# A change to a kernel

A Trainium2 kernel in raw Bass. Each change is traced through the code before it is run; then its result is given, and at the end why.

## The inputs

The reference program's inputs, by name, type and shape:

~~~text
L0_attn_x: float32 [2, 1024, 128]
L0_attn_W_qkv: float32 [384, 128]
L0_attn_W_out: float32 [128, 128]
L0_ffn_W1: float32 [8, 128, 512]
L0_ffn_b1: float32 [8, 512]
L0_ffn_W2: float32 [8, 512, 128]
L0_ffn_b2: float32 [8, 128]
L0_c: float32 [2, 128]
L0_wmod: float32 [128, 768]
~~~

## The kernel

This version passes the check below. Parts that the changes do not touch are left out, as marked.

~~~python
from contextlib import ExitStack
import concourse.bass as bass
from concourse import mybir
F32 = mybir.dt.float32
F16 = mybir.dt.float16
I32 = mybir.dt.int32
ALU = mybir.AluOpType
ACT = mybir.ActivationFunctionType
AX = mybir.AxisListType
P = 128
B, L, E = 2, 1024, 128
HEADS = 16
D = E // HEADS
CHUNK = 32
HALF = 4
HALVES = L // (P * HALF)
STEPS = B * HALVES
TILES = B * L // P
CPT = P // CHUNK
CPH = HALF * CPT
HG = P // CHUNK
# ... lines 22 to 25 left out
EXPERTS = 8
FF = 512
FC = FF // P
SLOTS = TILES + EXPERTS - 1
PLACES = TILES
NO_PLACE = EXPERTS * PLACES
LN_EPS = 1e-5
SCALE = float(D) ** -0.5
RSQRT_SEED = float(0x5F3759DF)
W = HALF * P
def build(nc, x_d, wqkv_d, wout_d, w1_d, b1_d, w2_d, b2_d, c_d, wmod_d, out_d):
    rows_d = nc.dram_tensor("rows_x1_h2", (B * L, 2 * E), F32, kind="Internal").ap()
    with ExitStack() as ctx:
        def sb(name, shape, dtype=F32):
            return ctx.enter_context(nc.sbuf_tensor(name, [P, *shape], dtype))
        def sem(name):
            return ctx.enter_context(nc.semaphore(name))
        ps = ctx.enter_context(nc.psum_tensor("ps", [P, 8, 512], F32))
# ... lines 44 to 49 left out
        wmod = sb("wmod", [6 * E])
        c_rows = sb("c_rows", [P])
        c_t = sb("c_t", [B])
        silu = sb("silu", [B])
        silu_tmp = sb("silu_tmp", [B])
# ... lines 55 to 66 left out
        before = sb("before", [P], F16)
        ones = sb("ones", [P], F16)
        causal = sb("causal", [CHUNK])
        iota_row = sb("iota_row", [P])
# ... lines 71 to 78 left out
        head_mask = sb("head_mask", [HG])
        den_mask = sb("den_mask", [HG])
        def two(name, shape, dtype=F32):
            return [sb(f"{name}{h}", shape, dtype) for h in range(2)]
        def one(name, shape, dtype=F32):
            return [sb(name, shape, dtype)] * 2
        stats = sb("stats", [TILES, 6])
        mean_var = sb("mean_var", [TILES, 2])
        rstd = sb("rstd", [TILES])
        stats2 = sb("stats2", [HALF, 6])
        mean_var2 = sb("mean_var2", [HALF, 2])
        rstd2 = sb("rstd2", [HALF])
        var = sb("var", [TILES])
        rs_a = sb("rs_a", [TILES])
        rs_b = sb("rs_b", [TILES])
        xn = two("xn", [HALF, E])
# ... lines 95 to 101 left out
        q_hi = two("q_hi", [W], F16)
        q_lo = two("q_lo", [W], F16)
        k_hi = one("k_hi", [W], F16)
        k_lo = one("k_lo", [W], F16)
        kx_all = sb("kx_all", [2, 2, CPH, HG, CHUNK], F16)
        kx_hi = [kx_all[:, 0, h, :, :, :] for h in range(2)]
        kx_lo = [kx_all[:, 1, h, :, :, :] for h in range(2)]
        k_tok = two("k_tok", [HALF, P])
        v_tok = two("v_tok", [HALF, GROUPS, GW])
        vx_t = one("vx_t", [CPH, HG, CHUNK])
        vx = [arena[:, 2 * W + h * CPH * OW:2 * W + (h + 1) * CPH * OW]
              .rearrange("p (c g n) -> p c g n", c=CPH, g=GROUPS) for h in range(2)]
        attn = one("attn", [GROUPS, CPH, CHUNK])
# ... lines 115 to 118 left out
        state = two("state", [HALF + 1, OW])
        den = two("den", [HEADS])
# ... lines 121 to 146 stand in the diff
        tot_i = sb("tot_i", [EXPERTS], I32)
        tiles_of = sb("tiles_of", [EXPERTS])
        ends = two("ends", [EXPERTS])
# ... lines 150 to 154 left out
        slot_gi = sb("slot_gi", [SLOTS], I32)
        slot_gm = sb("slot_gm", [SLOTS], I32)
        pick = sb("pick", [SLOTS], F16)
# ... lines 158 to 160 left out
        src_i = sb("src_i", [SLOTS], I32)
        dst_f = sb("dst_f", [SLOTS])
        dst_i = sb("dst_i", [SLOTS], I32)
        second = sb("second", [SLOTS])
        first = sb("first", [SLOTS])
        got = arena[:, :].rearrange("p (n a e) -> p n a e", n=SLOTS, a=2)
        h_row = two("h_row", [E])
        h_col = two("h_col", [P])
# ... lines 169 to 187 left out
        setup_pe = sem("setup_pe")
        setup_act = sem("setup_act")
        setup_dve = sem("setup_dve")
# ... lines 191 to 207 left out
        pe_rank = sem("pe_rank")
        pe_perm = sem("pe_perm")
# ... lines 210 to 216 left out
        act_kx = sem("act_kx")
        act_vx = sem("act_vx")
        act_aT = sem("act_aT")
        act_rank = sem("act_rank")
# ... lines 221 to 224 left out
        dve_klo = sem("dve_klo")
# ... lines 226 to 230 left out
        dve_x1 = sem("dve_x1")
        dve_h2 = sem("dve_h2")
        dve_perm = sem("dve_perm")
        pool_oh = sem("pool_oh")
        pool_v = sem("pool_v")
        dve_oh = sem("dve_oh")
# ... lines 237 to 256 left out
        scattered = sem("scattered")
# ... lines 258 to 266 left out
        def _(sp):
            with nc.allow_non_contiguous_dma(reason="rows of experts"):
                sp.dma_start(x_all[:, 0:HALF, :], x_d[0:W, :].rearrange("(t p) e -> p t e", p=P)).then_inc(in_x0, 16)
                sp.dma_start(c_rows[0:B, :], c_d).then_inc(in_small, 16)
                sp.dma_start(wqkv[:, :, :], wqkv_d.rearrange("(g o) e -> o g e", o=P)).then_inc(in_small, 16)
                sp.dma_start(wmod[:, :], wmod_d).then_inc(in_small, 16)
# ... lines 273 to 285 left out
                for s in range(STEPS):
# ... lines 287 to 289 left out
                    sp.dma_start(rows_d[s * W:(s + 1) * W, :].rearrange("(t p) c -> p t c", p=P),
                                 rows[s % 2][:, :, :, :].rearrange("p t a e -> p t (a e)")).then_inc(rows_out, 16)
                sp.wait_ge(rows_out, 16 * STEPS)
        @block.gpsimd
        def _(pool):
# ... lines 295 to 306 left out
            g.iota(col_head[:, :, NUM:GW], pattern=[[HG, GROUPS], [1, HG]], base=0, channel_multiplier=0,
                   **imprecise)
            pool.drain()
            g.affine_select(out=ident[:, :], in_=ident[:, :], compare_op=ALU.not_equal, fill=1.0, base=0,
                            pattern=[[-1, P]], channel_multiplier=1)
            g.affine_select(out=before[:, :], in_=before[:, :], compare_op=ALU.is_gt, fill=0.0, base=0,
                            pattern=[[1, P]], channel_multiplier=-1)
            for k in range(HG):
                pool.drain()
                rows_k = causal[k * CHUNK:(k + 1) * CHUNK, :]
                g.affine_select(out=rows_k, in_=rows_k, compare_op=ALU.is_ge, fill=0.0, base=0,
                                pattern=[[1, CHUNK]], channel_multiplier=-1)
            pool.drain()
# ... lines 320 to 322 left out
            def floor(y, f, i, m):
                g.tensor_copy(i, y)
                pool.drain()
                g.tensor_copy(f, i)
                pool.drain()
                g.tensor_tensor(m, f, y, ALU.subtract)
                pool.drain()
                g.tensor_scalar(m, m, 0.0, None, ALU.is_gt)
                pool.drain()
                g.tensor_tensor(f, f, m, ALU.subtract)
                pool.drain()
            def rest(x, f, divisor, out, m):
                g.tensor_scalar(m, f, -float(divisor), None, ALU.mult)
                pool.drain()
                g.tensor_tensor(out, x, m, ALU.add)
# ... lines 338 to 344 stand in the diff
                pool.drain()
                g.tensor_scalar(k, k, -1.0, None, ALU.add)
                pool.drain()
                g.tensor_tensor(t, x, k, ALU.mult)
                pool.drain()
                floor(t, f, i, m)
                g.tensor_tensor(x, f, k, ALU.mult)
                pool.drain()
                g.tensor_scalar(t, x, 1.0 / EXPERTS, None, ALU.mult)
                pool.drain()
# ... lines 355 to 389 stand in the diff
                if s >= 2:
                    pool.wait_ge(pe_xT, s - 1)
                for j in range(HALF):
                    t = s * HALF + j
                    last = g.tensor_scalar(xn[s % 2][:, j, :], x_all[:, t, :], mean_var[:, t, 0:1], rstd[:, t:t + 1],
                                           ALU.subtract, ALU.mult)
                last.then_inc(pool_xn, 1)
            pool.wait_ge(in_x, 16)
# ... lines 398 to 408 stand in the diff
                place_of(c).then_inc(pool_v, 1)
            pool.wait_ge(rows_out, 16 * STEPS)
# ... lines 411 to 420 left out
            for n in range(SLOTS):
# ... lines 422 to 424 left out
                g.indirect_dma_start(out=out_d, out_offset=bass.IndirectOffsetOnAxis(ap=dst_i[:, n:n + 1], axis=0),
                                     in_=done[:, n, :], in_offset=None, bounds_check=B * L - 1, oob_is_err=False
# ... lines 427 to 429 left out
        def _(act):
            a = nc.scalar
            act.wait_ge(setup_pe, 1)
            a.activation(silu_tmp[:, :], ps[:, 0, 0:B], ACT.Exp, scale=-1.0)
            a.activation(c_t[:, :], ps[:, 0, 0:B], ACT.Copy).then_inc(setup_act, 1)
            a.activation(w_t[:, :], ps[:, 1, 0:3 * E], ACT.Copy)
            a.activation(wo_t[:, :], ps[:, 2, 0:E], ACT.Copy)
            a.activation(b1[:, 0:EXPERTS * FC], ps[:, 3, 0:EXPERTS * FC], ACT.Copy)
            a.activation(b1[:, EXPERTS * FC:], ps[:, 3, 0:FC], ACT.Copy).then_inc(setup_act, 1)
            act.wait_ge(dve_cols, 1)
            for u in TURNS:
                has_a, _, has_c = parts_of(u)
                s, h, b = u + 1, (u + 1) % 2, (u + 1) // HALVES
                c = u - 1
                if has_c:
# ... lines 445 to 447 left out
                    a.activation(a_t[0][:, :], ps[:, 6, :], ACT.Copy).then_inc(act_aT, 1)
                if has_a:
# ... lines 450 to 458 left out
                    if s:
                        act.wait_ge(dve_klo, s)
# ... lines 461 to 467 left out
                    for k in range(HG):
                        last = a.activation(vx_t[h][:, :, k, :], ps[:, 3, :].rearrange("p (c m) -> p c m", m=CHUNK),
                                            ACT.Copy, scale=head_mask[:, k:k + 1])
                    last.then_inc(act_vTx, 1)
                    act.wait_ge(dve_q, s + 1)
                    a.activation(q_hi[h][:, :], q_t[h][:, :], ACT.Copy).then_inc(act_qhi, 1)
                    act.wait_ge(dve_k, s + 1)
                    a.activation(k_hi[h][:, :], k_t[h][:, :], ACT.Copy).then_inc(act_khi, 1)
                    for n in range(2):
                        kv = ps[:, 2 + n, :].rearrange("p (t c) -> p t c", t=2)
                        two_tiles = slice(2 * n, 2 * n + 2)
# ... lines 479 to 482 left out
                        a.activation(k_tok[h][:, two_tiles, :], kv[:, :, 0:P], ACT.Relu)
                        for t in range(2):
# ... lines 485 to 499 stand in the diff
                    for f in range(CPH // 4):
                        act.wait_ge(pe_vx, s * CPT + f + 1)
                        a.activation(vx[h][:, 4 * f:4 * f + 4, :, 0:NUM].rearrange("p c g n -> p (c g) n"),
                                     ps[:, 2 + f % 2, :].rearrange("p (c n) -> p c n", n=NUM),
                                     ACT.Copy).then_inc(act_vx, 1)
            def stage_expert(n, k):
                expert = act.value_load(slot_gm[0:1, bass.ds(n, 1)], min_val=0, max_val=EXPERTS - 1)
                a.activation(b1_now[:, bass.ds(n, 1), :].rearrange("p a c -> p (a c)"),
                             b1[:, bass.ds(expert * FC, 2 * FC)], ACT.Copy)
                a.activation(b2_now[:, bass.ds(n, 1), :].rearrange("p a e -> p (a e)"),
                             b2_pair[:, bass.ds(expert, 1), :].rearrange("p a e -> p (a e)"), ACT.Copy)
                a.activation(w1_now[k][:, :, :], w1[:, bass.ds(expert, 2), :], ACT.Copy).then_inc(act_w1, 1)
            def row(n, k):
                a.activation(h_row[k][:, :], got[:, bass.ds(n, 1), 1, :].rearrange("p a e -> p (a e)"),
                             ACT.Copy).then_inc(act_row, 1)
            def column(k):
                a.activation(h_col[k][:, :], ps[:, 6 + k, 0:P], ACT.Copy).then_inc(act_hT, 1)
# ... lines 517 to 531 left out
            act.drain()
# ... lines 533 to 556 left out
        def _(dve):
            v = nc.vector
            order = dve.drain
            def statistics(src, stats_of, means):
                for j, x in enumerate(src):
                    v.bn_stats(out=stats_of[:, j, :], in_=x)
                order()
# ... lines 564 to 576 stand in the diff
                    order()
                    v.scalar_tensor_tensor(r, rb, 1.5, r, ALU.add, ALU.mult)
# ... lines 579 to 595 stand in the diff
            v.tensor_scalar(part_i2[:, 0:1], part_i[:, :], 3, None, ALU.logical_shift_right)
            v.tensor_scalar(part_i2[:, 1:2], part_i[:, :], 3, HG - 1, ALU.logical_shift_right, ALU.bitwise_and)
            v.tensor_scalar(part_i2[:, 2:3], part_i[:, :], 5, None, ALU.logical_shift_right)
            dve.wait_ge(setup_pe, 2)
            v.tensor_copy(col_sa[:, :], ps[:, 4, 0:B])
            v.tensor_scalar(col_ca1[:, :], ps[:, 4, B:2 * B], 1.0, None, ALU.add).then_inc(dve_cols, 1)
            order()
            v.tensor_copy(part_f2[:, :], part_i2[:, :])
            v.tensor_scalar(part_far[:, :], part_f[:, :], float(2 * B * L), None, ALU.add)
            order()
            v.tensor_scalar(den_mask[:, :], iota_row[:, 0:HG], part_f2[:, 2:3], None, ALU.is_equal)
            v.tensor_scalar(state_mask[:, :], col_head[:, :, :].rearrange("p g c -> p (g c)"), part_f2[:, 0:1],
                            SCALE, ALU.is_equal, ALU.mult)
            v.tensor_scalar(head_mask[:, :], iota_row[:, 0:HG], part_f2[:, 1:2], None, ALU.is_equal).then_inc(masks, 1)
            order()
            v.memset(table[:, :], 0.0)
            v.memset(earlier[:, 0, :], 0.0)
            for h in range(2):
                v.memset(v_tok[h][:, :, :, NUM:GW], 1.0)
                v.tensor_copy(vx[h][:, :, :, NUM:GW].rearrange("p c g n -> p (c g) n"),
                              den_mask[:, :].unsqueeze(1).broadcast_to([P, CPH * GROUPS, HG]))
            def make_gates():
                gate_raw = row_mod[:, :, 0:4:3, :]
                dve.wait_ge(setup_pe, 3)
# ... lines 620 to 622 left out
                for b in range(B):
                    v.scalar_tensor_tensor(gate_abs[:, b, :, :], gate_raw[:, b, :, :], -1.0, gate_raw[:, b, :, :],
                                           ALU.mult, ALU.max)
                    v.tensor_scalar(gate_sgn[:, b, :, :], gate_raw[:, b, :, :], 0.0, 2.0, ALU.is_ge, ALU.mult)
# ... lines 627 to 633 left out
                dve.wait_ge(setup_act, 2)
# ... lines 635 to 654 left out
            def divide(s, j):
# ... lines 656 to 660 left out
                v.reciprocal(rden[j % 2][:, :], den[j % 2][:, :])
                order()
                v.tensor_tensor(
                    heads_out[s % 2][:, j, :].rearrange("p (g k d) -> p g k d", g=GROUPS, k=HG),
                    o_ps[:, :, 0:NUM].rearrange("p g (k d) -> p g k d", k=HG),
                    rden[j % 2][:, :].rearrange("p (g k) -> p g k", g=GROUPS).unsqueeze(3)
                    .broadcast_to([P, GROUPS, HG, D]), ALU.mult).then_inc(dve_ao, 1)
            for u in TURNS:
                has_a, has_b, has_c = parts_of(u)
                s, h = u + 1, (u + 1) % 2
                c, hc = u - 1, (u - 1) % 2
                if has_b:
# ... lines 673 to 678 left out
                if has_c:
                    dve.wait_ge(pe_y, c + 1)
                    if c >= 2:
                        dve.wait_ge(rows_out, 16 * (c - 1))
                        dve.wait_ge(pool_oh, c - 1)
                    v.tensor_tensor(rows[hc][:, :, 0, :], ps[:, 7, :].rearrange("p (t e) -> p t e", e=E),
                                    x_all[:, c * HALF:(c + 1) * HALF, :], ALU.add).then_inc(dve_x1, 1)
                    order()
                    statistics([rows[hc][:, j, 0, :] for j in range(HALF)], stats2, mean_var2)
# ... lines 688 to 696 stand in the diff
                    statistics([x_all[:, t, :] for t in range(HALF, TILES)], stats[:, HALF:, :], mean_var[:, HALF:, :])
                if has_a:
                    dve.wait_ge(act_eq, s + 1)
                    v.scalar_tensor_tensor(q_t[h][:, :], e_q[h][:, :], 1.0, q_t[h][:, :], ALU.min,
                                           ALU.add).then_inc(dve_q, 1)
                    dve.wait_ge(act_ek, s + 1)
# ... lines 703 to 709 stand in the diff
                    for j in range(HALF):
                        v.scalar_tensor_tensor(xn2[:, j, :], rows[hc][:, j, 0, :], mean_var2[:, j, 0:1],
                                               row_cb1[:, b, :], ALU.subtract, ALU.mult)
                if has_b:
                    mask_sums(u, 2)
                if has_c:
                    if not has_b:
                        order()
                    for j in range(HALF):
                        last = v.scalar_tensor_tensor(rows[hc][:, j, 1, :], xn2[:, j, :], rstd2[:, j:j + 1],
                                                      row_mod[:, b, 1, :], ALU.mult, ALU.add)
                    last.then_inc(dve_h2, 1)
                if has_b:
                    mask_attention(u, 3)
                if has_a:
# ... lines 725 to 727 left out
                    v.tensor_tensor(k_lo[h][:, :], k_t[h][:, :], k_hi[h][:, :], ALU.subtract).then_inc(dve_klo, 1)
                if has_b:
                    mask_sums(u, 3)
                if has_a:
# ... lines 732 to 757 stand in the diff
            v.tensor_tensor(rt_m[1][:, :], rt_f[1][:, :], rt_t[1][:, :], ALU.is_gt)
# ... lines 759 to 777 stand in the diff
            order()
            v.tensor_copy(tiles_of[:, :], tot_i[:, :])
            v.tensor_copy(rt_i[1][:, :], rt_r[1][:, :])
# ... lines 781 to 802 stand in the diff
            v.tensor_tensor(passed[:, :, :], ends[0][:, :].unsqueeze(1).broadcast_to(all_s),
                            iota_row[:, 0:SLOTS].unsqueeze(2).broadcast_to(all_s), ALU.is_le)
            order()
            v.tensor_tensor(weighed[:, :, :], passed[:, :, :], tiles_of[:, :].unsqueeze(1).broadcast_to(all_s), ALU.mult)
            v.tensor_reduce(slot_g[:, :], passed[:, :, :], axis=AX.X, op=ALU.add)
            order()
            v.tensor_reduce(slot_b[:, :], weighed[:, :, :], axis=AX.X, op=ALU.add)
            v.tensor_copy(slot_gi[:, :], slot_g[:, :])
# ... lines 811 to 817 stand in the diff
            order()
            v.tensor_scalar(pick[:, :], slot_c[:, :], part_f[:, 0:1], None, ALU.is_equal).then_inc(dve_pick, 1)
# ... lines 820 to 825 left out
            v.tensor_scalar(first[:, :], tok_f[:, :], L + 0.5, None, ALU.is_lt)
# ... lines 827 to 840 left out
            def gate_of(n):
                v.tensor_scalar(gate_a[:, :], gates[:, 1, 1, :], second[:, bass.ds(n, 1)], None, ALU.mult)
                order()
                v.scalar_tensor_tensor(gate_b[:, :], gates[:, 0, 1, :], first[:, bass.ds(n, 1)], gate_a[:, :],
# ... lines 845 to 863 left out
        def _(pe):
            def mm(out, lhsT, rhs, start=True, stop=True, **k):
                return nc.tensor.matmul(out, lhsT, rhs, start=start, stop=stop, **k)
# ... lines 867 to 870 left out
            tr(ps[:, 0, 0:B], c_rows[0:B, :], B)
# ... lines 872 to 874 left out
            tr(ps[:, 3, 0:EXPERTS * FC], b1_rows[0:EXPERTS * FC, :], EXPERTS * FC).then_inc(setup_pe, 1)
            def chunk_attention(s, r):
                h, i = s % 2, GROUPS * s + r
# ... lines 878 to 884 stand in the diff
                for c in range(CPH):
                    o = ps[:, r % 2, c * CHUNK:(c + 1) * CHUNK]
                    cs = slice(c * CHUNK, (c + 1) * CHUNK)
                    hi = kx_hi[h][rp, c, :, :].rearrange("p k m -> p (k m)")
                    lo = kx_lo[h][rp, c, :, :].rearrange("p k m -> p (k m)")
                    mm(o, hi, q_hi[h][rp, cs], stop=False)
                    mm(o, hi, q_lo[h][rp, cs], start=False, stop=False)
                    last = mm(o, lo, q_hi[h][rp, cs], start=False)
                last.then_inc(pe_qk, 1)
            def chunk_sums(s, j):
# ... lines 895 to 899 left out
                for c in range(CPT):
                    n = (c + 1) * CHUNK
                    last = mm(ps[:, 4 + c // 2, (c % 2) * OW:(c % 2 + 1) * OW], k_tok[h][0:n, j, :],
                              v_tok[h][0:n, j, :, :].rearrange("p g c -> p (g c)"))
                last.then_inc(pe_ds, 1)
            def outputs(s, j):
                h, bank = s % 2, 6 + j % 2
# ... lines 907 to 910 left out
                if j >= 2:
                    pe.wait_ge(dve_ao, HALF * s + j - 1)
# ... lines 913 to 922 stand in the diff
                mm(ps[:, bank, 0:OW], q_t[h][:, j * P:(j + 1) * P], at_start, stop=False, skip_group_check=True)
                for c in range(1, CPT):
                    t = j * P + c * CHUNK
                    mm(ps[c * CHUNK:(c + 1) * CHUNK, bank, 0:OW], q_t[h][:, t:t + CHUNK],
                       part[h][:, j, c - 1, :], start=False, stop=False, skip_group_check=True)
                for c in range(CPT):
                    for r in range(GROUPS):
                        last = mm(ps[c * CHUNK:(c + 1) * CHUNK, bank, r * GW:(r + 1) * GW],
# ... lines 931 to 951 stand in the diff
                    j = 2 * n + t
                    last = mm(ps[:, 2 + n, t * 256:t * 256 + 256], h_t[s % 2][:, j * P:(j + 1) * P], w_t[:, E:])
                last.then_inc(pe_kv, 1)
            for u in TURNS:
                has_a, has_b, has_c = parts_of(u)
                s, h = u + 1, (u + 1) % 2
                c = u - 1
                if has_b:
                    chunk_attention(u, 0)
                if has_c:
# ... lines 962 to 965 left out
                if has_b:
                    chunk_sums(u, 0)
                if has_c:
                    pe.wait_ge(act_aT, c + 1)
# ... lines 970 to 975 stand in the diff
                        pe.wait_ge(dve_xn, 1)
                    else:
                        pe.wait_ge(pool_xn, s)
                        pe.wait_ge(act_vx, CPT * s - 1)
# ... lines 980 to 990 stand in the diff
                    pe.wait_ge(act_h, s + 1)
                    if s:
                        pe.wait_ge(act_vx, CPT * s)
                    mm(ps[:, 3, :], w_t[:, 0:E], h_t[h][:, :]).then_inc(pe_q, 1)
                if has_b:
                    chunk_sums(u, 1)
                if has_a:
                    mm(ps[:, 2, :], w_t[:, E:2 * E], h_t[h][:, :]).then_inc(pe_k, 1)
                if has_b:
                    chunk_attention(u, 2)
                if has_a:
                    pe.wait_ge(act_eq, s + 1)
                    mm(ps[:, 3, :], w_t[:, 2 * E:], h_t[h][:, :]).then_inc(pe_vT, 1)
                if has_b:
# ... lines 1005 to 1008 left out
                if has_b:
# ... lines 1010 to 1013 left out
                if u < 0:
                    pe.wait_ge(setup_dve, 2)
                    for b in range(B):
                        last = mm(ps[:, 6 + b, :], silu_bc[:, b, :], wmod[:, 2 * E:])
# ... lines 1018 to 1029 stand in the diff
                            pe.wait_ge(act_vt, 2 * s + f + 1)
                        else:
                            pe.wait_ge(act_vx, s * CPT + f - 1)
                        for i in range(4):
                            last = tr(ps[:, 2 + f % 2, i * P:(i + 1) * P],
                                      vx_t[h][:, 4 * f + i, :, :].rearrange("p k m -> p (k m)"))
                        last.then_inc(pe_vx, 1)
# ... lines 1037 to 1049 stand in the diff
                tr(ps[:, 6 + k, 0:P], h_row[k][:, :]).then_inc(pe_hT, 1)
            def hidden(k):
                for x in range(2):
                    for c in range(FC):
                        last = mm(ps[:, 2 * k + x, c * P:(c + 1) * P], w1_now[k][:, x, c * P:(c + 1) * P], h_col[k][:, :])
                    last.then_inc(pe_w1, 1)
            def second_layer(k, x, expert):
                for c in range(FC):
                    last = mm(ps[:, 4 + k, 0:E], hid[k][:, x, c, :],
# ... lines 1059 to 1113 left out
    out = nc.dram_tensor("out_rows", (B * L, E), F32, kind="ExternalOutput").ap()
# ... lines 1115 to 1117 left out
~~~

## The check

Each version is built for the chip and then run in the instruction-level simulator with its race detector on. The run must end, and the outputs must be finite and agree with the reference within bounds. A version can fail by a data race, a semaphore race, a deadlock, NaN or inf, wrong values, a read of memory that it has not written, or a refusal by the build. The simulator fills memory that was never written with NaN and refuses most reads of bytes that still belong to an earlier tile.

## Change 1, to the kernel above

~~~diff
--- before.py
+++ after.py
@@ -121,26 +121,27 @@
         rden = two("rden", [HEADS])
         heads_out = one("heads_out", [HALF, E])
         a_t = one("a_t", [W])
-        rows = two("rows", [HALF, 2, E])
+        rows_all = sb("rows", [2, HALF, 2, E])
+        rows = [rows_all[:, k, :, :, :] for k in range(2)]
         xn2 = sb("xn2", [HALF, E])
         gate_abs = xn2[:, :, :].rearrange("p (b k) e -> p b k e", b=B)
         gate_sgn = a_t[0][:, :].rearrange("p (b k e) -> p b k e", b=B, k=2)
-        rt_s = two("rt_s", [HALF])
-        rt_t = two("rt_t", [HALF])
-        rt_i = two("rt_i", [HALF], I32)
-        rt_f = two("rt_f", [HALF])
-        rt_m = two("rt_m", [HALF])
-        rt_g = two("rt_g", [HALF])
-        rt_r = two("rt_r", [HALF])
-        rt_k = two("rt_k", [HALF])
-        rt_i2 = two("rt_i2", [HALF], I32)
-        rt_i3 = two("rt_i3", [HALF], I32)
-        onehot = two("onehot", [HALF, EXPERTS], F16)
-        earlier = sb("earlier", [STEPS, EXPERTS], F16)
+        rt_s = two("rt_s", [2 * HALF])
+        rt_t = two("rt_t", [2 * HALF])
+        rt_i = two("rt_i", [2 * HALF], I32)
+        rt_f = two("rt_f", [2 * HALF])
+        rt_m = two("rt_m", [2 * HALF])
+        rt_g = sb("rt_g", [TILES])
+        rt_r = two("rt_r", [2 * HALF])
+        rt_k = two("rt_k", [2 * HALF])
+        rt_i2 = sb("rt_i2", [2 * HALF], I32)
+        rt_i3 = sb("rt_i3", [2 * HALF], I32)
+        onehot = sb("onehot", [TILES, EXPERTS], F16)
+        earlier = sb("earlier", [STEPS - 1, EXPERTS], F16)
         rank_sb = sb("rank_sb", [HALF, EXPERTS])
-        rank8 = two("rank8", [HALF, EXPERTS])
-        oh_place = two("oh_place", [HALF, P], F16)
-        oh_token = two("oh_token", [HALF, P], F16)
+        rank8 = two("rank8", [2 * HALF, EXPERTS])
+        oh_place = two("oh_place", [2 * HALF, P], F16)
+        oh_token = two("oh_token", [2 * HALF, P], F16)
         table = sb("table", [P])
         table16 = sb("table16", [P], F16)
         total = sb("total", [EXPERTS])
@@ -338,7 +339,8 @@
                 pool.drain()
             def expert_of(c):
                 h2 = rows[c % 2][:, :, 1, :]
-                x, t, i, f, m, k = (buf[0][:, :] for buf in (rt_s, rt_t, rt_i, rt_f, rt_m, rt_g))
+                x, t, i, f, m = (buf[0][:, 0:HALF] for buf in (rt_s, rt_t, rt_i, rt_f, rt_m))
+                k = rt_g[:, c * HALF:(c + 1) * HALF]
                 g.tensor_tensor(x, h2[:, :, 0], h2[:, :, 1], ALU.add)
                 pool.drain()
                 g.tensor_scalar(k, x, 0.0, 2.0, ALU.is_ge, ALU.mult)
@@ -355,35 +357,36 @@
                 floor(t, f, i, m)
                 rest(x, f, EXPERTS, k, m)
                 for j in range(HALF):
-                    g.tensor_scalar(onehot[0][:, j, :], iota_row[:, 0:EXPERTS], k[:, j:j + 1], None, ALU.is_equal)
+                    g.tensor_scalar(onehot[:, c * HALF + j, :], iota_row[:, 0:EXPERTS], k[:, j:j + 1], None, ALU.is_equal)
                 pool.drain()
                 for j in range(HALF):
                     last = g.tensor_tensor(earlier[:, c + 1, :], earlier[:, c if j == 0 else c + 1, :],
-                                           onehot[0][:, j, :], ALU.add)
+                                           onehot[:, c * HALF + j, :], ALU.add)
                     if j < HALF - 1:
                         pool.drain()
                 return last
             def place_of(c):
-                x, t, i, f, m = (buf[0][:, :] for buf in (rt_r, rt_t, rt_i, rt_f, rt_m))
-                g.tensor_tensor(rank8[0][:, :, :], rank_sb[:, :, :], onehot[0][:, :, :], ALU.mult)
+                x, t, i, f, m, k = (buf[0][:, 0:HALF] for buf in (rt_r, rt_t, rt_i, rt_f, rt_m, rt_k))
+                tiles, r8 = slice(c * HALF, (c + 1) * HALF), rank8[0][:, 0:HALF, :]
+                g.tensor_tensor(r8, rank_sb[:, :, :], onehot[:, tiles, :], ALU.mult)
                 pool.drain()
                 for n in (EXPERTS // 2, EXPERTS // 4):
-                    g.tensor_tensor(rank8[0][:, :, 0:n], rank8[0][:, :, 0:n], rank8[0][:, :, n:2 * n], ALU.add)
+                    g.tensor_tensor(r8[:, :, 0:n], r8[:, :, 0:n], r8[:, :, n:2 * n], ALU.add)
                     pool.drain()
-                g.tensor_tensor(x, rank8[0][:, :, 0], rank8[0][:, :, 1], ALU.add)
+                g.tensor_tensor(x, r8[:, :, 0], r8[:, :, 1], ALU.add)
                 pool.drain()
                 g.tensor_scalar(t, x, 1.0 / P, None, ALU.mult)
                 pool.drain()
                 floor(t, f, i, m)
                 rest(x, f, P, t, m)
-                g.tensor_scalar(rt_k[0][:, :], rt_g[0][:, :], float(PLACES), None, ALU.mult)
-                pool.drain()
-                g.tensor_tensor(rt_k[0][:, :], rt_k[0][:, :], f, ALU.add)
+                g.tensor_scalar(k, rt_g[:, tiles], float(PLACES), None, ALU.mult)
+                pool.drain()
+                g.tensor_tensor(k, k, f, ALU.add)
                 pool.drain()
                 for j in range(HALF):
                     tile = c * HALF + j
                     g.tensor_scalar(oh_place[0][:, j, :], iota_row[:, :], t[:, j:j + 1], None, ALU.is_equal)
-                    last = g.tensor_scalar(oh_token[0][:, j, :], iota_row[:, :], rt_k[0][:, j:j + 1],
+                    last = g.tensor_scalar(oh_token[0][:, j, :], iota_row[:, :], k[:, j:j + 1],
                                            token1[:, tile:tile + 1], ALU.is_equal, ALU.mult)
                 return last
             def norm_x(s):
@@ -398,11 +401,12 @@
             pool.wait_ge(dve_stats, 1)
             norm_x(1)
             norm_x(2)
-            for c in range(STEPS - 1):
+            for c in range(STEPS - 2):
                 pool.wait_ge(dve_h2, c + 1)
                 expert_of(c).then_inc(pool_oh, 1)
                 if c == 0:
                     norm_x(3)
+            for c in range(STEPS - 2):
                 pool.wait_ge(act_rank, c + 1)
                 if c:
                     pool.wait_ge(pe_perm, c)
@@ -485,15 +489,17 @@
                             last = a.activation(v_tok[h][:, 2 * n + t, :, 0:NUM],
                                                 kv[:, t, P:].rearrange("p (g c) -> p g c", g=GROUPS), ACT.Copy)
                         last.then_inc(act_vt, 1)
-                    act.wait_ge(dve_klo, s + 1)
-                    for k in range(HG):
-                        last = a.activation(kx_lo[h][:, :, k, :], k_lo[h][:, :].rearrange("p (c m) -> p c m", m=CHUNK),
-                                            ACT.Copy, scale=head_mask[:, k:k + 1])
-                    last.then_inc(act_kx, 1)
-                if has_c and c < STEPS - 1:
-                    act.wait_ge(pe_rank, c + 1)
-                    if c:
-                        act.wait_ge(pool_v, c)
+                    if s:
+                        act.wait_ge(dve_klo, s + 1)
+                        for k in range(HG):
+                            last = a.activation(kx_lo[h][:, :, k, :],
+                                                k_lo[h][:, :].rearrange("p (c m) -> p c m", m=CHUNK),
+                                                ACT.Copy, scale=head_mask[:, k:k + 1])
+                        last.then_inc(act_kx, 1)
+                if u >= 2 and u - 2 < STEPS - 2:
+                    act.wait_ge(pe_rank, u - 1)
+                    if u > 2:
+                        act.wait_ge(pool_v, u - 2)
                     a.activation(rank_sb[:, :, :].rearrange("p t e -> p (t e)"), ps[:, 6, 0:HALF * EXPERTS],
                                  ACT.Copy).then_inc(act_rank, 1)
                 if has_a:
@@ -564,13 +570,14 @@
                 for j in range(len(src)):
                     v.bn_aggr(out=means[:, j, :], in_=stats_of[:, j, :])
                 order()
-            def root(means, root_of, n):
-                r, x, ra, rb = root_of[:, 0:n], var[:, 0:n], rs_a[:, 0:n], rs_b[:, 0:n]
-                v.tensor_scalar(x, means[:, 0:n, 1], LN_EPS, None, ALU.add)
+            def root_seed(means, r, x):
+                v.tensor_scalar(x, means[:, :, 1], LN_EPS, None, ALU.add)
                 order()
                 v.tensor_scalar(r.bitcast(I32), x.bitcast(I32), -0.5, RSQRT_SEED, ALU.mult, ALU.add)
                 order()
-                for _ in range(3):
+            def root_steps(r, x, steps):
+                ra, rb = rs_a[:, 0:x.shape[1]], rs_b[:, 0:x.shape[1]]
+                for _ in range(steps):
                     v.scalar_tensor_tensor(ra, r, -0.5, x, ALU.mult, ALU.mult)
                     order()
                     v.tensor_tensor(rb, ra, r, ALU.mult)
@@ -579,17 +586,18 @@
                     order()
             dve.wait_ge(in_x0, 16)
             statistics([x_all[:, j, :] for j in range(HALF)], stats, mean_var)
-            root(mean_var, rstd, HALF)
+            root_seed(mean_var[:, 0:HALF, :], rstd[:, 0:HALF], var[:, 0:HALF])
+            root_steps(rstd[:, 0:HALF], var[:, 0:HALF], 3)
+            dve.wait_ge(setup_act, 1)
+            v.tensor_scalar(silu_tmp[:, :], silu_tmp[:, :], 1.0, None, ALU.add)
+            order()
+            v.reciprocal(silu[:, :], silu_tmp[:, :])
+            order()
+            v.tensor_tensor(silu[:, :], silu[:, :], c_t[:, :], ALU.mult).then_inc(setup_dve, 1)
             for j in range(HALF):
                 last = v.tensor_scalar(xn[0][:, j, :], x_all[:, j, :], mean_var[:, j, 0:1], rstd[:, j:j + 1],
                                        ALU.subtract, ALU.mult)
             last.then_inc(dve_xn, 1)
-            dve.wait_ge(setup_act, 1)
-            v.tensor_scalar(silu_tmp[:, :], silu_tmp[:, :], 1.0, None, ALU.add)
-            order()
-            v.reciprocal(silu[:, :], silu_tmp[:, :])
-            order()
-            v.tensor_tensor(silu[:, :], silu[:, :], c_t[:, :], ALU.mult).then_inc(setup_dve, 1)
             order()
             v.tensor_copy(silu_bc[:, :, :], silu[:, :].unsqueeze(2).broadcast_to([P, B, P])).then_inc(setup_dve, 1)
             dve.wait_ge(const, 1)
@@ -688,9 +696,14 @@
                 if has_b:
                     mask_attention(u, 1)
                 if has_c:
-                    root(mean_var2, rstd2, HALF)
+                    root_seed(mean_var2[:, :, :], rstd2[:, :], var[:, 0:HALF])
+                    root_steps(rstd2[:, :], var[:, 0:HALF], 1)
                 if has_b:
                     mask_sums(u, 1)
+                    order()
+                if has_c:
+                    root_steps(rstd2[:, :], var[:, 0:HALF], 2)
+                if has_b:
                     mask_attention(u, 2)
                 if u < 0:
                     dve.wait_ge(in_x, 16)
@@ -703,7 +716,8 @@
                     v.scalar_tensor_tensor(k_t[h][:, :], e_k[h][:, :], 1.0, k_t[h][:, :], ALU.min,
                                            ALU.add).then_inc(dve_k, 1)
                 if u < 0:
-                    root(mean_var[:, HALF:, :], rstd[:, HALF:], TILES - HALF)
+                    root_seed(mean_var[:, HALF:, :], rstd[:, HALF:], var[:, HALF:])
+                    root_steps(rstd[:, HALF:], var[:, HALF:], 3)
                     v.memset(den[0][:, :], 0.0).then_inc(dve_stats, 1)
                 if has_c:
                     b = c // HALVES
@@ -732,26 +746,33 @@
                     for k in range(HG):
                         last = v.tensor_scalar(kx_hi[h][:, :, k, :], k_hi[h][:, :].rearrange("p (c m) -> p c m", m=CHUNK),
                                                head_mask[:, k:k + 1], None, ALU.mult)
+                    if s == 0:
+                        order()
+                        for k in range(HG):
+                            last = v.tensor_scalar(kx_lo[h][:, :, k, :],
+                                                   k_lo[h][:, :].rearrange("p (c m) -> p c m", m=CHUNK),
+                                                   head_mask[:, k:k + 1], None, ALU.mult)
                     last.then_inc(dve_kx, 1)
                     for n in range(2):
                         two_tiles = slice(2 * n, 2 * n + 2)
                         dve.wait_ge(act_vt, 2 * s + n + 1)
                         v.scalar_tensor_tensor(k_tok[h][:, two_tiles, :], e_kt[h][:, two_tiles, :], 1.0,
                                                k_tok[h][:, two_tiles, :], ALU.min, ALU.add).then_inc(dve_kt, 1)
-                if u >= 2:
-                    dve.wait_ge(pe_perm, u - 1)
+                if u >= 3:
+                    dve.wait_ge(pe_perm, u - 2)
                     v.tensor_tensor(table[:, :], table[:, :], ps[:, 7, 0:P], ALU.add).then_inc(dve_perm, 1)
                 if has_b:
                     for j in range(HALF):
                         divide(u, j)
-            c = STEPS - 1
-            h2 = rows[c % 2][:, :, 1, :]
-            order()
-            v.tensor_tensor(rt_s[1][:, :], h2[:, :, 0], h2[:, :, 1], ALU.add)
+            c0 = (STEPS - 2) * HALF
+            whole = rt_g[:, c0:]
+            order()
+            v.tensor_tensor(rt_s[1][:, :].rearrange("p (k t) -> p k t", k=2), rows_all[:, :, :, 1, 0],
+                            rows_all[:, :, :, 1, 1], ALU.add)
             order()
             v.scalar_tensor_tensor(rt_t[1][:, :], rt_s[1][:, :], -1.0, rt_s[1][:, :], ALU.mult, ALU.max)
             v.scalar_tensor_tensor(rt_i[1][:, :], rt_s[1][:, :], -1.0, rt_s[1][:, :], ALU.mult, ALU.max)
-            v.tensor_scalar(rt_g[1][:, :], rt_s[1][:, :], 0.0, 2.0, ALU.is_ge, ALU.mult)
+            v.tensor_scalar(whole, rt_s[1][:, :], 0.0, 2.0, ALU.is_ge, ALU.mult)
             order()
             v.tensor_copy(rt_f[1][:, :], rt_i[1][:, :])
             order()
@@ -759,19 +780,21 @@
             order()
             v.tensor_tensor(rt_f[1][:, :], rt_f[1][:, :], rt_m[1][:, :], ALU.subtract)
             order()
-            v.scalar_tensor_tensor(rt_i[1][:, :], rt_g[1][:, :], -1.0, rt_f[1][:, :], ALU.add, ALU.mult)
-            order()
-            v.tensor_scalar(rt_i2[1][:, :], rt_i[1][:, :], EXPERTS - 1, None, ALU.bitwise_and)
-            order()
-            v.tensor_copy(rt_g[1][:, :], rt_i2[1][:, :])
-            order()
-            v.tensor_tensor(onehot[1][:, :, :], iota_row[:, 0:EXPERTS].unsqueeze(1).broadcast_to([P, HALF, EXPERTS]),
-                            rt_g[1][:, :].unsqueeze(2).broadcast_to([P, HALF, EXPERTS]), ALU.is_equal).then_inc(dve_oh, 1)
+            v.scalar_tensor_tensor(rt_i[1][:, :], whole, -1.0, rt_f[1][:, :], ALU.add, ALU.mult)
+            order()
+            v.tensor_scalar(rt_i2[:, :], rt_i[1][:, :], EXPERTS - 1, None, ALU.bitwise_and)
+            order()
+            v.tensor_copy(whole, rt_i2[:, :])
+            order()
+            v.tensor_tensor(onehot[:, c0:, :], iota_row[:, 0:EXPERTS].unsqueeze(1).broadcast_to([P, 2 * HALF, EXPERTS]),
+                            whole.unsqueeze(2).broadcast_to([P, 2 * HALF, EXPERTS]), ALU.is_equal).then_inc(dve_oh, 1)
+            dve.wait_ge(pe_perm, STEPS - 2)
+            v.tensor_tensor(table[:, :], table[:, :], ps[:, 7, 0:P], ALU.add).then_inc(dve_perm, 1)
             all_s = [P, SLOTS, EXPERTS]
             dve.wait_ge(pe_total, 1)
             v.tensor_scalar(tot_i[:, :], ps[:, 5, 0:EXPERTS], float(P - 1), None, ALU.add)
-            v.tensor_tensor(rank8[1][:, :, :], ps[:, 6, 0:HALF * EXPERTS].rearrange("p (t e) -> p t e", e=EXPERTS),
-                            onehot[1][:, :, :], ALU.mult)
+            v.tensor_tensor(rank8[1][:, :, :], ps[:, 3, 0:2 * HALF * EXPERTS].rearrange("p (t e) -> p t e", e=EXPERTS),
+                            onehot[:, c0:, :], ALU.mult)
             order()
             v.tensor_scalar(tot_i[:, :], tot_i[:, :], 7, None, ALU.logical_shift_right)
             v.tensor_reduce(rt_r[1][:, :], rank8[1][:, :, :], axis=AX.X, op=ALU.add)
@@ -781,22 +804,22 @@
             order()
             v.tensor_copy(ends[0][:, 0:1], tiles_of[:, 0:1])
             v.tensor_tensor(ends[0][:, 1:], tiles_of[:, 1:], tiles_of[:, 0:EXPERTS - 1], ALU.add)
-            v.tensor_scalar(rt_i2[1][:, :], rt_i[1][:, :], P - 1, None, ALU.bitwise_and)
-            v.tensor_scalar(rt_i3[1][:, :], rt_i[1][:, :], 7, None, ALU.logical_shift_right)
+            v.tensor_scalar(rt_i2[:, :], rt_i[1][:, :], P - 1, None, ALU.bitwise_and)
+            v.tensor_scalar(rt_i3[:, :], rt_i[1][:, :], 7, None, ALU.logical_shift_right)
             order()
             v.tensor_copy(ends[1][:, 0:2], ends[0][:, 0:2])
             v.tensor_tensor(ends[1][:, 2:], ends[0][:, 2:], ends[0][:, 0:EXPERTS - 2], ALU.add)
-            v.tensor_copy(rt_r[1][:, :], rt_i2[1][:, :])
-            v.tensor_copy(rt_k[1][:, :], rt_i3[1][:, :])
+            v.tensor_copy(rt_r[1][:, :], rt_i2[:, :])
+            v.tensor_copy(rt_k[1][:, :], rt_i3[:, :])
             order()
             v.tensor_copy(ends[0][:, 0:4], ends[1][:, 0:4])
             v.tensor_tensor(ends[0][:, 4:], ends[1][:, 4:], ends[1][:, 0:EXPERTS - 4], ALU.add)
-            v.scalar_tensor_tensor(rt_k[1][:, :], rt_g[1][:, :], float(PLACES), rt_k[1][:, :], ALU.mult, ALU.add)
-            v.tensor_tensor(oh_place[1][:, :, :], iota_row[:, :].unsqueeze(1).broadcast_to([P, HALF, P]),
-                            rt_r[1][:, :].unsqueeze(2).broadcast_to([P, HALF, P]), ALU.is_equal)
-            order()
-            for j in range(HALF):
-                t = c * HALF + j
+            v.scalar_tensor_tensor(rt_k[1][:, :], whole, float(PLACES), rt_k[1][:, :], ALU.mult, ALU.add)
+            v.tensor_tensor(oh_place[1][:, :, :], iota_row[:, :].unsqueeze(1).broadcast_to([P, 2 * HALF, P]),
+                            rt_r[1][:, :].unsqueeze(2).broadcast_to([P, 2 * HALF, P]), ALU.is_equal)
+            order()
+            for j in range(2 * HALF):
+                t = c0 + j
                 last = v.tensor_scalar(oh_token[1][:, j, :], iota_row[:, :], rt_k[1][:, j:j + 1],
                                        token1[:, t:t + 1], ALU.is_equal, ALU.mult)
             last.then_inc(dve_v, 1)
@@ -811,7 +834,7 @@
             order()
             v.tensor_tensor(slot_c[:, :], iota_row[:, 0:SLOTS], slot_b[:, :], ALU.subtract)
             v.tensor_scalar(slot_gm[:, :], slot_gi[:, :], EXPERTS - 1, None, ALU.bitwise_and)
-            dve.wait_ge(pe_perm, STEPS)
+            dve.wait_ge(pe_perm, STEPS - 1)
             v.tensor_tensor(table16[:, :], table[:, :], ps[:, 4, 0:P], ALU.add)
             order()
             v.scalar_tensor_tensor(slot_c[:, :], slot_g[:, :], float(PLACES), slot_c[:, :], ALU.mult, ALU.add)
@@ -878,7 +901,8 @@
                 if r == 0:
                     pe.wait_ge(dve_qlo, s + 1)
                     pe.wait_ge(dve_kx, s + 1)
-                    pe.wait_ge(act_kx, s + 1)
+                    if s:
+                        pe.wait_ge(act_kx, s)
                 if i >= 2:
                     pe.wait_ge(dve_at, i - 1)
                 rp = slice(r * CHUNK, (r + 1) * CHUNK)
@@ -913,10 +937,12 @@
                 elif j == 0:
                     if s == 0:
                         pe.wait_ge(dve_gates, 1)
+                    elif s >= 2:
+                        pe.wait_ge(act_rank, s - 1)
                     else:
-                        pe.wait_ge(act_rank, s)
-                elif s >= 2:
-                    pe.wait_ge(dve_perm, s - 1)
+                        pe.wait_ge(act_aT, s)
+                elif s >= 3:
+                    pe.wait_ge(dve_perm, s - 2)
                 elif s:
                     pe.wait_ge(dve_x1, s)
                 at_start = state[h][:, j, :] if (j or s % HALVES == 0) else state[1 - h][:, HALF, :]
@@ -931,21 +957,19 @@
                                   attn[h][:, r, j * CPT + c, :], vx[h][:, j * CPT + c, r, :],
                                   start=False, stop=True, skip_group_check=True)
                 last.then_inc(pe_o, 1)
-            def ranks(c, engines_oh, count):
-                oh = onehot[1 if c == STEPS - 1 else 0]
-                pe.wait_ge(engines_oh, count)
-                out = ps[:, 6, 0:HALF * EXPERTS].rearrange("p (t e) -> p t e", e=EXPERTS)
-                mm(out, before[:, :], oh[:, :, :], stop=False, skip_group_check=True)
-                for j in range(HALF - 1):
-                    n = HALF - 1 - j
-                    mm(out[:, j + 1:, :], ones[:, :], oh[:, j:j + 1, :].broadcast_to([P, n, EXPERTS]),
+            def ranks(bank, first, n, c):
+                out = ps[:, bank, 0:n * EXPERTS].rearrange("p (t e) -> p t e", e=EXPERTS)
+                mm(out, before[:, :], onehot[:, first:first + n, :], stop=False, skip_group_check=True)
+                for j in range(n - 1):
+                    mm(out[:, j + 1:, :], ones[:, :],
+                       onehot[:, first + j:first + j + 1, :].broadcast_to([P, n - 1 - j, EXPERTS]),
                        start=False, skip_group_check=True)
-                mm(out, ones[:, :], earlier[:, c:c + 1, :].broadcast_to([P, HALF, EXPERTS]),
+                mm(out, ones[:, :], earlier[:, c:c + 1, :].broadcast_to([P, n, EXPERTS]),
                    start=False, skip_group_check=True).then_inc(pe_rank, 1)
-            def places(bank, k):
-                for j in range(HALF):
+            def places(bank, k, n):
+                for j in range(n):
                     last = mm(ps[:, bank, 0:P], oh_token[k][:, j, :], oh_place[k][:, j, :], start=(j == 0),
-                              stop=(j == HALF - 1))
+                              stop=(j == n - 1))
                 last.then_inc(pe_perm, 1)
             def by_token(s, n):
                 for t in range(2):
@@ -970,6 +994,11 @@
                     for j in range(HALF):
                         last = mm(ps[:, 7, j * P:(j + 1) * P], a_t[0][:, j * P:(j + 1) * P], wo_g[:, c // HALVES, :])
                     last.then_inc(pe_y, 1)
+                if u < 0:
+                    pe.wait_ge(setup_dve, 1)
+                    for k in range(2):
+                        last = mm(ps[:, 4, k * B:(k + 1) * B], wmod[:, k * E:(k + 1) * E], silu[:, :])
+                    last.then_inc(setup_pe, 1)
                 if has_a:
                     if s == 0:
                         pe.wait_ge(setup_act, 2)
@@ -980,11 +1009,6 @@
                     for j in range(HALF):
                         last = tr(ps[:, 2, j * P:(j + 1) * P], xn[h][:, j, :])
                     last.then_inc(pe_xT, 1)
-                if u < 0:
-                    pe.wait_ge(setup_dve, 1)
-                    for k in range(2):
-                        last = mm(ps[:, 4, k * B:(k + 1) * B], wmod[:, k * E:(k + 1) * E], silu[:, :])
-                    last.then_inc(setup_pe, 1)
                 if has_b:
                     chunk_attention(u, 1)
                 if has_a:
@@ -1018,12 +1042,13 @@
                     last.then_inc(setup_pe, 1)
                 if has_b:
                     chunk_sums(u, 3)
-                if u >= 2:
-                    pe.wait_ge(pool_v, u - 1)
+                if u == 3:
+                    pe.wait_ge(pool_v, 1)
                     pe.wait_ge(dve_x1, u)
-                    places(7, 0)
-                if has_c and c < STEPS - 1:
-                    ranks(c, pool_oh, c + 1)
+                    places(7, 0, HALF)
+                if u >= 2 and u - 2 < STEPS - 2:
+                    pe.wait_ge(pool_oh, u - 1)
+                    ranks(6, (u - 2) * HALF, HALF, u - 2)
                 if has_a:
                     for f in range(CPH // 4):
                         if f < 2:
@@ -1037,13 +1062,17 @@
                 if has_b:
                     for j in range(HALF):
                         outputs(u, j)
-            ranks(STEPS - 1, dve_oh, 1)
-            mm(ps[:, 5, 0:EXPERTS], ones[:, :], earlier[:, STEPS - 1, :], stop=False)
-            for j in range(HALF):
-                last = mm(ps[:, 5, 0:EXPERTS], ones[:, :], onehot[1][:, j, :], start=False, stop=(j == HALF - 1))
+            pe.wait_ge(pool_v, 2)
+            pe.wait_ge(dve_x1, STEPS)
+            places(7, 0, HALF)
+            pe.wait_ge(dve_oh, 1)
+            ranks(3, (STEPS - 2) * HALF, 2 * HALF, STEPS - 2)
+            mm(ps[:, 5, 0:EXPERTS], ones[:, :], earlier[:, STEPS - 2, :], stop=False)
+            for t in range((STEPS - 2) * HALF, TILES):
+                last = mm(ps[:, 5, 0:EXPERTS], ones[:, :], onehot[:, t, :], start=False, stop=(t == TILES - 1))
             last.then_inc(pe_total, 1)
             pe.wait_ge(dve_v, 1)
-            places(4, 1)
+            places(4, 1, 2 * HALF)
             pe.wait_ge(dve_pick, 1)
             mm(ps[:, 2, 0:SLOTS], table16[:, :], pick[:, :]).then_inc(pe_slots, 1)
             def row_transposed(k):
~~~

### Trace

1. The diff, hunk by hunk.
- Buffers: `rows` becomes two views of `rows_all`. `rt_*` widens to 8 columns. `rt_g` and `onehot` become single 16-tile buffers. `earlier` shrinks to 3 rows.
- Pool: `expert_of` and `place_of` index by tile. Their loops cover c = 0, 1 only and are split in two.
- ACT: `kx_lo` is skipped at s = 0, and the rank copy moves to turns u = 2, 3.
- DVE setup: `root` is split, and silu comes before xn.
- DVE turns: the rstd2 Newton steps are split 1 + 2, `kx_lo` is written at s = 0, and the table add is guarded by `u >= 3`.
- DVE tail: handles 8 tiles, with a table add after the loop. The last `pe_perm` wait is STEPS-1.
- PE: `act_kx` wait, bank 6 and 7 waits in `outputs`, `ranks` and `places` generalised, setup matmul moved earlier, tail uses banks 7, 3, 5 and 4.

2. Constants: HALVES = 1024/512 = 2, STEPS = 4, TILES = 16. Stage c is `c = u - 1`, so c = 3 needs turn u = 4. The first turn is -1, since `s = u + 1` must reach 0. The old code confirms u = 4: `if u >= 2: wait_ge(pe_perm, u - 1)` gave counts 1, 2, 3 for u = 2, 3, 4, matching three Pool places, and the old tail waited for STEPS = 4. The `TURNS` line is left out, but c = 3 fixes its last turn.

3. `rows_all`: does k match the tiles? Stage 2 writes `rows[0]` and stage 3 `rows[1]`. The tail reads k = 0 then k = 1 as tiles 8..11, 12..15, which matches `c0 = 8`. Stage 2 overwrites `rows[0]` after `pool_oh >= 1`, and stage 3 overwrites `rows[1]` after `pool_oh >= 2`. Closed by `dve.wait_ge(pool_oh, c - 1)`.

4. Pool: `expert_of(0)` writes onehot 0..3 and earlier[1]; `expert_of(1)` writes onehot 4..7 and earlier[2]. Earlier has rows 0..2, so the indices fit. DVE zeroes earlier[0] before its first `dve_h2`. Scratch reuse between the calls is separated by `pool.drain()`. `rt_g` holds eight columns until `place_of` reads them, with distinct slices per c. A possible race with PE reading `onehot[:, 0:4]` closes because the second call touches only 4..7. `oh_place[0]` is rewritten by `place_of(1)` only after `pe_perm >= 1`.

5. Rank chain, could it stop? At u = 2 PE waits `pool_oh >= 1` and issues `ranks(6, 0, 4, 0)`. ACT at u = 2 waits `pe_rank >= 1` and copies. Pool, past `expert_of(1)` with `dve_h2 >= 2` from u = 2, sees `act_rank >= 1` and raises `pool_v` to 1. At u = 3 PE waits `pool_v >= 1`, runs `places`, then waits `pool_oh >= 2` and runs the second ranks. ACT waits `pe_rank >= 2` and `pool_v >= 1`. Pool then places tile group 1 after `act_rank >= 2`, giving `pool_v` 2. No cycle appears.

6. Banks. `outputs(2,0)` and `outputs(3,0)` reuse bank 6 after `act_rank` 1 and 2. `outputs(1,0)` follows `act_aT >= 1`, the last printed reader there. Bank 7 at s = 3 waits `dve_perm >= 1`, raised at u = 3. The tail's bank 3 gets 64 fp32 columns, 256 bytes, within one bank. Its last V reads precede the vx work that `outputs` consumed.

7. `kx_lo` at s = 0: does `k_lo` exist first? The `k_lo` subtraction precedes the block on DVE, and `order()` stands before the new loop. `last` carries `dve_kx`. PE waits `dve_kx >= s + 1`, and for s = 1, 2, 3 `act_kx >= s`, matching three ACT increments. The later ACT write into `kx_lo[1]` is a different half.

8. Newton split: the first step runs through `order()`. `mask_sums(u, 1)` is followed by `order()`, then two steps. At u = 4 without B, the first step already ended in `order()`. `var` is not rewritten in between by any printed line. Total three steps, as before.

9. Setup order: silu needs `setup_act` 1, which needs `setup_pe` 1 only. PE now waits `setup_dve >= 1` before the xn transposes. DVE raises it before `dve_xn`, so neither waits on the other. `setup_pe` still reaches 2 from this matmul, and ACT's `setup_act` 2 follows from the first.

10. Now the `places` counts. PE calls `places(7, 0, HALF)` at `if u == 3` (pe_perm 1), again after the loop (pe_perm 2), then `places(4, 1, 2 * HALF)` (pe_perm 3). Two results land in bank 7, so two table adds are due.

11. DVE adds, by hand: u = 2 none. u = 3 waits `pe_perm >= 1` and adds group 0. The guard is `if u >= 3`, so u = 4 also enters: it waits `pe_perm >= 2` and adds group 1. Does that hang? PE's post-loop `places` needs `pool_v` 2 and `dve_x1` 4, and DVE raised the latter earlier in u = 4. It proceeds.

12. After the loop DVE executes `dve.wait_ge(pe_perm, STEPS - 2)`, that is 2, already met, then `v.tensor_tensor(table[:, :], table[:, :], ps[:, 7, 0:P], ALU.add)` once more. No printed PE write to bank 7 lies between. Group 1 (tiles 4..7, tokens 512..1023) is therefore added twice. Nothing subtracts or clears it before `table16` is formed. Ordering is sound: `order()` calls separate the two adds.

13. What the doubling does. `first` compares `tok_f` with L + 0.5, which suggests the table holds token + 1. Values 513..1024 become 1026..2048, integers that F16 still holds, so the indices become 1025, 1027, ..., 2047. These pass `bounds_check=B * L - 1`. The exact decode is left out, but either way the slots of group 1 name other tokens. Destinations 512..1023 of `out_d` then get no scatter, and odd rows above 1024 get two writers, some from the wrong expert.

14. Which symptom comes first? No printed instruction fills the output other than the scatter, so rows 512..1023 keep the simulator's NaN fill, and the finite test fails on them. If that fill were zero, the same rows would be wrong values. Duplicate scatters might instead be reported as a race; the ordering lines of the scatter are left out. The arithmetic fault itself occurs on every schedule.

15. Weighing: buffers, banks and waits close in steps 3 to 9. The certain fault is the third table add, at u = 4 plus the tail, for two bank 7 results. The forecast is a run that ends with output rows never written, read back as NaN, with wrong values the nearest alternative.

Verdict before the run: it produces NaN or inf (chance of passing: 4 in 100).

### Result

The version failed with a data race.

~~~text
RaceCondition: Single-core race (core 0)
WRITE(out_rows) without proper synchronization with prior op WRITE(out_rows) that updates scattered to 48, but this WRITE only waited on scattered >= 32. Both are SDMA packets (numbered per (queue, engine) ring, over the whole run, in the order their producers registered them): prior is packet #9 on SWDGE queue 0 (qPoolDynamic) engine 6; current is packet #13 on SWDGE queue 0 (qPoolDynamic) engine 0: different SDMA engines of one queue, and nothing but a waited semaphore orders packets across engines. Remedy: wait the earlier DMA's semaphore before issuing the later one, or keep every packet o [cut]
Prior Instruction I-348 :  PL DMACopy out=[dt.float32@out_rows_set:[[128, 2048], [1, 128]]] in=[dt.float32@arena_set+512:[[5888, 128], [1, 128]], dt.int32@dst_i_set+2:[[23, 128], [1, 1]], R[Pool_val_2047_346]] queue=qPoolDynamic mode=Copy oob_is_err=False cce_op=AluOpType.bypass single_packet=False ant_dge_precooked=False  update:S[scattered]+=16
Current Instruction I-364 :  PL DMACopy out=[dt.float32@out_rows_set:[[128, 2048], [1, 128]]] in=[dt.float32@arena_set+1024:[[5888, 128], [1, 128]], dt.int32@dst_i_set+4:[[23, 128], [1, 1]], R[Pool_val_2047_362]] queue=qPoolDynamic mode=Copy oob_is_err=False cce_op=AluOpType.bypass single_packet=False ant_dge_precooked=False  update:S[scattered]+=16
~~~

## Trying a fix

Step 12 found it: group 1 enters `table` twice. The doubled entries make the indices of step 13 repeat rows of other slots, so current I-364 (`dst_i` column 4, waited `scattered >= 32`) overlaps prior I-348 (column 2, updates to 48).

~~~diff
--- before.py
+++ after.py
@@ -759,5 +759,5 @@
                         v.scalar_tensor_tensor(k_tok[h][:, two_tiles, :], e_kt[h][:, two_tiles, :], 1.0,
                                                k_tok[h][:, two_tiles, :], ALU.min, ALU.add).then_inc(dve_kt, 1)
-                if u >= 3:
+                if u == 3:
                     dve.wait_ge(pe_perm, u - 2)
                     v.tensor_tensor(table[:, :], table[:, :], ps[:, 7, 0:P], ALU.add).then_inc(dve_perm, 1)
~~~

Turn 3 adds group 0, the tail adds group 1, and bank 4 supplies the last eight tiles, so each token should enter once and the scatters should name distinct rows. `dve_perm` now ends at 2 instead of 3; its printed wait needs only 1. A left-out wait for 3 would hang, and wrong values behind the race remain possible, but the counts and indices recounted from the printed lines agree. Chance of passing: 91 in 100.

The patched version passed the check.

The run confirms the count: one add in turn 3 and one in the tail, with the same waits and scatters otherwise, pass the check, though the patched version was not run on a chip. It cures the fault, adds no order and gives up no printed part of the change. Keeping `if u >= 3:` and dropping the tail add would also leave two adds; no run tested that. How doubled entries become shared rows rests on the left-out decode.

## Why change 1 failed

The deciding rule, in the message and in the Trainium skill's DMA page, is that nothing orders writes across SDMA engines except a waited semaphore. With unique rows the same short wait is harmless.

Before the change, three `places` results went to bank 7 and `if u >= 2:` added each once; the last result stayed in bank 4 and was added into `table16`. On a chip, the doubled entries would likely give rows an unordered or wrong writer and leave rows 512..1023 with none.

The trace in hindsight. Steps 10 to 13 reach the cause, and their arithmetic recounts correctly.

Step 14 goes wrong in the ranking. It says "Duplicate scatters might instead be reported as a race" and then puts the NaN in the unwritten rows first. It assumed that the run would reach the output comparison. The check text says that the simulator runs with its race detector on, so two unordered writes stop the run before the outputs are read.

The printed code shows a `for n in range(SLOTS)` loop of 23 indirect DMAs into one `out_d`, and step 13 had already given them shared rows. Only waits or explicit Pool drains that order every pair of scatters sharing a row would have prevented the race, and the trace had seen none, so a data race deserved the first place and NaN or inf the second. Step 15 repeats the error. That rows 512..1023 would read back as NaN was not run.

To carry over. When an accumulation is moved from a loop to its tail, count the adds against the produced results. If a surplus add corrupts scatter indices, check for rows shared by overlapping DMAs before predicting what the final output comparison sees.
